# A change to a kernel

A Trainium2 kernel in raw Bass. Each change is traced through the code before it is run; then its result is given, and at the end why.

## The inputs

From the reference program:

~~~python
kernel_name = 'mk_decoder_postln_d1_seqx_r8_f287f1'
~~~

The reference program's inputs, by name, type and shape:

~~~text
x: float32 [32, 64, 128]
ctx_1024: float32 [32, 64, 128]
L0_attn_wq_sem: float32 [128, 64]
L0_attn_wk_sem: float32 [128, 64]
L0_attn_wq_geo: float32 [128, 64]
L0_attn_wk_geo: float32 [128, 64]
L0_attn_wv: float32 [128, 128]
L0_attn_wo: float32 [128, 128]
L0_attn_k_sem_null: float32 [64]
L0_attn_k_geo_null: float32 [64]
L0_attn_v_null: float32 [128]
L0_xattn_Wq: float32 [128, 128]
L0_xattn_bq: float32 [128]
L0_xattn_Wk: float32 [128, 128]
L0_xattn_bk: float32 [128]
L0_xattn_Wv: float32 [128, 128]
L0_xattn_bv: float32 [128]
L0_xattn_Wo: float32 [128, 128]
L0_xattn_bo: float32 [128]
L0_ffn_W1: float32 [8, 128, 512]
L0_ffn_b1: float32 [8, 512]
L0_ffn_W2: float32 [8, 512, 128]
L0_ffn_b2: float32 [8, 128]
L0_ffn_Wr: float32 [128, 8]
L0_ffn_br: float32 [8]
~~~

## The kernel

This version passes the check below. Parts that the changes do not touch are left out, as marked.

~~~python
from contextlib import ExitStack
import numpy as np
import concourse.bass as bass
from concourse import mybir
ALU = mybir.AluOpType
ACT = mybir.ActivationFunctionType
AX = mybir.AxisListType
F32 = mybir.dt.float32
BF16 = mybir.dt.bfloat16
I32 = mybir.dt.int32
U32 = mybir.dt.uint32
P = 128
B, T, D = 32, 64, 128
H, HD = 16, 8
E, F = 8, 512
NT = B * T // P
BPT = P // T
EPS = 1e-5
STRIPS, HPS = 4, 4
FC = F // P
SLOTS = (NT * P + E * (P - 1)) // P
PAD_ROWS = NT + 1
REGION = PAD_ROWS * P
ROW = D + 2
NO_TOKEN = 1 << 20
WROW = F + FC
SCALE = 0.5
RING = 6
AHEAD = 8
PAIR = 2 * (HD + 1)
KW = T + 1
EXT = D + E
UCOLS = E + 2 * BPT * 4
CHUNK = 3
APART = 6
WIDE = D + UCOLS
CONSTS = [("ident", 128), ("cos8", 8), ("sin4", 4), ("strip_head", 4), ("causal", T),
# ... lines 38 to 44 left out
NCONST = _at
FIRST_CONSTS, SECOND_CONSTS = COL["center"][0], COL["tap_of"][0]
def routed_at(t):
    return max(t + 2, 5 + t // 2)
class Group:
    def __init__(self, n, first, size):
        self.n, self.first, self.size = n, first, size
        self.tiles, self.span = range(first, first + size), slice(first, first + size)
        self.ready = routed_at(first + size - 1)
        self.parts = (size + 1) // 2
        self.more = self.parts - 1
        self.mixed_at = self.ready + (2 if self.ready + 1 >= NT else 3)
        self.wide_before = 0
    def part(self, k):
        return slice(self.first + 2 * k, min(self.first + 2 * k + 2, self.first + self.size))
GROUPS = [Group(0, 0, 4), Group(1, 4, 4), Group(2, 8, 4), Group(3, 12, 4)]
WHOLE = GROUPS[2]
TILES_FIRST = WHOLE.first + WHOLE.size
FIRST = -(-(TILES_FIRST * P - E * (P - 1)) // P)
LATER = SLOTS - FIRST
for _g in GROUPS[1:]:
    _g.wide_before = GROUPS[_g.n - 1].wide_before + (GROUPS[_g.n - 1].parts > 1)
LAST = GROUPS[-1]
BEHIND = GROUPS[1:]
CONTEXT_AT = {2: 0, 3: 1, 4: 2, 12: 3, 13: 4, 14: 5}
def due(step, lag):
    return [g for g in GROUPS if g.ready + lag == step]
def due_mixed(step, lag):
    return [g for g in GROUPS if g.mixed_at + g.more + lag == step]
def first_mixed_in(step):
    return [g for g in GROUPS if g.mixed_at == step]
def second_mixed_in(step):
    return [g for g in GROUPS if g.more and g.mixed_at + 1 == step]
def chosen_in(step):
    return due_mixed(step, 1) if step < NT - 2 else due_mixed(step, 2) if step == NT - 1 else []
def placed_in(step):
    return [g for g in due_mixed(step, 2) if step < NT - 1]
def routed_in(step):
    return [t for t in range(APART) if routed_at(t) == step]
def decoder_layer(nc, a, out):
    with ExitStack() as ctx:
        def sb(name, shape, dt=F32):
            return ctx.enter_context(nc.sbuf_tensor(name, shape, dt))
        def sem(name):
            return ctx.enter_context(nc.semaphore(name))
        rows_dram = nc.dram_tensor("token_rows", (E * REGION + P, ROW), F32, kind="Internal").ap()
        ps = ctx.enter_context(nc.psum_tensor("ps", [P, 8, 512], F32))
# ... lines 92 to 94 left out
        zero_col, exp_first = sb("zero_col", [P, 1]), sb("exp_first", [P, 1])
        wqk, wv, wo = sb("wqk", [P, 256]), sb("wv", [P, P]), sb("wo", [P, P])
        xattn_w = sb("xattn_w", [P, 4, P])
        cols = sb("cols", [P, 5])
# ... lines 99 to 104 left out
        def const(name, parts=P):
            lo, hi = COL[name]
            return consts[0:parts, lo:hi]
        ident = const("ident")
        tri_b, ones_b = cb[:, 0:P], cb[:, P:2 * P]
        ident_b, causal_b = cb[:, 2 * P:3 * P], cb[:, 3 * P:3 * P + KW]
# ... lines 111 to 153 left out
        S = {name: sem(name) for name in """
            wqk_in consts_in center_in late_consts_in router_in weights_in wv_in cols_in vnull_in wo_in x_in0 x_in1 x_in2 x_in3 x_in4 x_in5 x_in6
            x_all_in ctxT_in ffn_in ids_in pads_made pads_in zero_made mask_ready blocks_clear blocks_zero knull_ready vnull_ready
            proj_done rope_b_done rope_done v_done qkT_ready k4_ready
            v_ready null_e_ready scored used0 used1 max_ready probsT_done probsT_ready null_v_ready attn_done attn_w attn_r
            attn_ready attnT_done attnT_ready wo_done wo_used wo_spread x_zeros stats_ready
            folds1_done folds1_ready folds2_done folds2_ready wvo_ready ctx_sums sk_done bq_ready sk_ready sk_taps_ready
# ... lines 161 to 171 left out
        X_LOADS = [(0, 1), (1, 2), (2, 3), (3, 4), (4, 8), (8, 12), (12, 16)]
        x_in = [S[f"x_in{k}"] for k, (lo, hi) in enumerate(X_LOADS) for _ in range(lo, hi)]
        class SlotValues:
            def __init__(self, eng, name, highest):
                self.regs = {n: eng.alloc_register(f"{name}{n}") for n in range(SLOTS)}
                self.eng, self.highest = eng, highest
            def load_first(self, table):
                self.eng.reg_load([self.regs[n] for n in range(FIRST)], table[0:1, 0:FIRST])
            def load_later(self, table):
                self.eng.reg_load([self.regs[n] for n in range(FIRST, SLOTS)], table[0:1, 0:LATER])
            def of(self, n):
                return nc.snap(self.regs[n], min_val=0, max_val=self.highest)
        used = [S[f"used{half}"] for half in range(2)]
        gathered = [S[f"gathered{r}"] for r in range(AHEAD)]
        w1_in = [S[f"w1_in{r}"] for r in range(RING)]
        strips_ps = ps[:, 0:STRIPS, 0:HPS * KW].rearrange("p s (h k) -> p s h k", k=KW)
        turned_ps = ps[:, 4, :]
        wo_ps, routed_ps, wide_ps = ps[:, 5, 256:384], ps[:, 5, 384:512], ps[:, 5, 256:256 + WIDE]
        attn_ps, free6 = ps[:, 6, 0:H * (HD + 1)], ps[:, 6, 144:512]
        qkT_ps, v_ps, attnT_ps = ps[:, 7, 0:256], ps[:, 7, 256:384], ps[:, 7, 384:512]
        counts_ps = ps[:, 2, 0:E]
        def proj_ps(t):
            return ps[:, {1: 6, 2: 4}.get(t, 5), 0:256]
        def alone(step):
            return step >= NT
        def mean_ps(g):
            return ps[:, 0, 0:8 * g.size] if alone(g.ready + 1) else free6[:, 272:272 + 8 * g.size]
        def mix_ps(g, k):
            n = EXT * (g.part(k).stop - g.part(k).start)
            return ps[:, 1 + k, 0:n] if alone(g.mixed_at) else free6[:, 0:n]
        def ranks_ps(g):
            return ps[:, 3, 0:E * g.size] if g in BEHIND else free6[:, 304:304 + E * g.size]
        def scale_routed(eng, ops, g):
            eng.wait_ge(S["rstd_ready"], g.n + 1)
            eng.wait_ge(S["wo_used"], g.first + g.size)
            if g.first < APART:
                eng.wait_ge(S["routed_ready"], routed_at(min(g.first + g.size, APART) - 1) - routed_at(0) + 1)
            ops.tensor_tensor(x1[:, g.span, D:], y_all[:, g.span, D:], rstd[:, 0, g.span].unsqueeze(2).to_broadcast([P, g.size, UCOLS]),
                              ALU.mult).then_inc(S["scaled_ready"], 1)
        def taps(eng, ops, g):
            eng.wait_ge(S["m_exp"], g.n + 1)
            shape = [P, g.size, 8, 8]
            ops.tensor_tensor(w_taps[:, 0:g.size, :, :], w_tok[:, g.span, :].unsqueeze(2).to_broadcast(shape),
                              const("tap_of").rearrange("p (r c) -> p r c", c=8).unsqueeze(1).to_broadcast(shape),
                              ALU.mult).then_inc(S["taps_ready"], 1)
# ... lines 217 to 228 left out
        def _(sp):
            def load_x(k):
                lo, hi = X_LOADS[k]
                sp.dma_start(xT[:, lo:hi, :], a["xT"][:, lo * P:hi * P].rearrange("d (t p) -> d t p", p=P)).then_inc(S[f"x_in{k}"], 16)
            load_x(0)
            sp.dma_start(wqk[:, :], a["wqk"]).then_inc(S["wqk_in"], 16)
            sp.dma_start(consts[:, 0:FIRST_CONSTS], a["consts"][:, 0:FIRST_CONSTS]).then_inc(S["consts_in"], 16)
            sp.dma_start(wv[:, :], a["wv"]).then_inc(S["wv_in"], 16)
# ... lines 237 to 254 left out
            def fill_region(e):
                region = rows_dram[e * REGION:(e + 1) * REGION, :].rearrange("(p k) w -> p k w", k=PAD_ROWS)
                sp.dma_start(region, pad_rows[:, :, :]).then_inc(S["pads_in"], 16)
# ... lines 258 to 263 left out
            def load_rows(n):
                if n >= AHEAD:
                    sp.wait_ge(S["gxT_done"], n - AHEAD + 1)
                sp.dma_start(g_rows[:, n, :], rows_dram[bass.ds(slot_rows.of(n), P), :]).then_inc(gathered[n % AHEAD], 16)
            def load_w1(n):
                if n >= RING:
                    sp.wait_ge(S["gel_ready"], (n - (RING - 1)) * 2)
                sp.dma_start(w1[:, n % RING, :], a["w1"][bass.ds(slot_experts.of(n) * P, P), :]).then_inc(w1_in[n % RING], 16)
# ... lines 272 to 301 left out
            def rope_add(t):
                pool.wait_ge(S["rope_b_done"], t + 1)
                r = t % 4
                ra = roped[:, r, :].rearrange("p (h c) -> p h c", c=HD)[:, :, 0:4]
                nc.gpsimd.tensor_tensor(ra, ra, rope_b[:, r, :].rearrange("p (h c) -> p h c", c=4), ALU.add).then_inc(S["rope_done"], 1)
            def k_blocks(t):
                pool.wait_ge(S["qkT_ready"], t + 1)
                r = t % 2
                src = qkT[:, r, P:2 * P].rearrange("p (b k) -> p b k", b=BPT).unsqueeze(2).to_broadcast([P, BPT, HPS, T])
                m = const("strip_head").unsqueeze(1).unsqueeze(3).to_broadcast([P, BPT, HPS, T])
                nc.gpsimd.tensor_tensor(k4[:, r, :, :, 0:T], src, m, ALU.mult).then_inc(S["k4_ready"], 1)
            def null_values(t):
                pool.wait_ge(S["null_e_ready"], t + 1)
                if t >= 2:
                    pool.wait_ge(S["attn_w"], t - 1)
                r = t % 2
                nc.gpsimd.tensor_tensor(null_v[:, r, :].rearrange("p (h w) -> p h w", w=HD + 1),
                                        null_e[:, r, :].unsqueeze(2).to_broadcast([P, H, HD + 1]),
                                        vnull[:, :].rearrange("p (h w) -> p h w", w=HD + 1), ALU.mult).then_inc(S["null_v_ready"], 1)
            def inverse_std(g):
                pool.wait_ge(S["eps_ready"], g.n + 1)
                nc.gpsimd.tensor_tensor(rstd[:, 0, g.span], var_eps[:, 0, g.span], const("minus_half")[:, g.span], ALU.pow).then_inc(S["rstd_ready"], 1)
            def second_inverse_std(g):
                pool.wait_ge(S["squared"], g.first + g.size)
                nc.gpsimd.tensor_scalar(var_eps[:, 1, g.span], square_sum[:, g.span], 1.0 / D, EPS, ALU.mult, ALU.add).then_inc(S["eps2_ready"], 1)
                pool.wait_ge(S["eps2_ready"], g.n + 1)
                nc.gpsimd.tensor_tensor(rstd[:, 1, g.span], var_eps[:, 1, g.span], const("minus_half")[:, g.span], ALU.pow).then_inc(S["rstd2_ready"], 1)
            def context_bias(c):
                pool.wait_ge(S["cw_taken"], c + 1)
                cw_c = cw[:, CHUNK * c:min(CHUNK * c + CHUNK, NT), :]
                nc.gpsimd.tensor_tensor(cw_c, cw_c, bvo[:, :].unsqueeze(1).to_broadcast(list(cw_c.shape)), ALU.add).then_inc(S["cw_ready"], 1)
            def scatter(g, tiles):
                pool.wait_ge(S["slots_ready"], g.n + 1)
                pool.wait_ge(S["gate_ready"], g.n + 1)
                pool.wait_ge(S["x2_ready"], g.first + g.size)
                for t in tiles:
                    pool.indirect_dma_start(out=rows_dram, out_offset=bass.IndirectOffsetOnAxis(ap=slots[:, t:t + 1], axis=0),
                                            in_=rows[:, t, :], in_offset=None, bounds_check=E * REGION - 1,
                                            oob_is_err=False).then_inc(S["scattered_first" if t < TILES_FIRST else "scattered"], 16)
# ... lines 341 to 377 left out
                    nc.gpsimd.tensor_copy(wo_route[:, :, 0:D], wo[:, :].unsqueeze(1).to_broadcast([P, NT - APART, D])).then_inc(S["wo_spread"], 1)
                    pool.wait_ge(S["late_consts_in"], 16)
                    pool.wait_ge(S["ids_in"], 16)
                    nc.gpsimd.tensor_copy(rows[:, :, D + 1:D + 2].bitcast(I32).squeeze(2), token_ids[:, :])
                for g in due(t, 1):
                    taps(pool, nc.gpsimd, g)
            g1, g2, g3 = BEHIND
            scatter(g1, g1.tiles[:2])
            inverse_std(g3)
            second_inverse_std(g2)
            scatter(g1, g1.tiles[2:])
            scatter(g2, g2.tiles)
            second_inverse_std(g3)
            scatter(g3, g3.tiles)
            def deviation(n):
                pool.wait_ge(S["z_eps"], n + 1)
                nc.gpsimd.tensor_tensor(z_rstd[:, n % 2, 1:2], z_rstd[:, n % 2, 0:1], const("minus_half")[:, 0:1], ALU.pow).then_inc(S["z_rs"], 1)
            def store(n):
                pool.wait_ge(S["z_ready"], n + 1)
                pool.indirect_dma_start(out=out, out_offset=bass.IndirectOffsetOnAxis(ap=g_rows[:, n, D + 1:D + 2].bitcast(U32), axis=0),
                                        in_=g_rows[:, n, 0:D], in_offset=None, bounds_check=NT * P - 1,
                                        oob_is_err=False).then_inc(S["stored"], 16)
            deviation(0)
            for n in range(SLOTS):
                if n + 1 < SLOTS:
                    deviation(n + 1)
                store(n)
        @block.tensor
        def _(pe):
            def project(t):
                pe.wait_ge(x_in[t], 16)
                if t >= 3:
                    pe.wait_ge(S["rope_b_done"], t)
                if t >= 7:
                    pe.wait_ge(S["wo_used"], t - 6)
                nc.tensor.matmul(proj_ps(t), xT[:, t, :], wqk[:, :], start=True, stop=True).then_inc(S["proj_done"], 1)
            def turn_qk(t):
                r = t % 4
                pe.wait_ge(S["rope_done"], t + 1)
                if t >= 1:
                    pe.wait_ge(S["v_ready"], t)
                if t >= 5:
                    pe.wait_ge(S["attnT_ready"], t - 4)
                nc.tensor.transpose(qkT_ps[:, 0:128], roped[:, r, 0:128], ident)
                nc.tensor.transpose(qkT_ps[:, 128:256], roped[:, r, 128:256], ident)
                for b in range(BPT):
                    for half in range(2):
                        heads = wv[:, :].rearrange("d (g two w) -> d two g w", two=2, w=HD)[:, half, :, :]
                        last = nc.tensor.matmul(v_ps[64 * half:64 * half + 64, b * T:(b + 1) * T], xT[:, t, b * T:(b + 1) * T],
                                                heads, start=True, stop=True)
                last.then_inc(S["v_done"], 1)
            def scores(t):
                r = t % 2
                if t >= 1:
                    pe.wait_ge(used[0], t)
                    pe.wait_ge(used[1], t)
                for s in range(STRIPS):
                    for b in range(BPT):
                        k = b if s < 2 else 1 - b
                        rows_k = slice(64 * k, 64 * k + 64)
                        nc.tensor.matmul(ps[b * T:(b + 1) * T, s, 0:HPS * KW], ident_b[rows_k, rows_k],
                                         causal_b[rows_k, :].unsqueeze(1).to_broadcast([T, HPS, KW]),
                                         start=True, stop=False, skip_group_check=True)
                pe.wait_ge(S["k4_ready"], t + 1)
                for s in range(STRIPS):
                    rows_s = slice(32 * s, 32 * s + 32)
                    for b in range(BPT):
                        last = nc.tensor.matmul(ps[b * T:(b + 1) * T, s, 0:HPS * KW], qkT[rows_s, r, b * T:(b + 1) * T],
                                                k4[rows_s, r, b, :, :].rearrange("p h k -> p (h k)"),
                                                start=False, stop=True, skip_group_check=True)
                last.then_inc(S["scored"], 1)
            def turn_probs(t, half):
                r = t % 2
                pe.wait_ge(used[half], t + 1)
                if t + half >= 1:
                    pe.wait_ge(S["probsT_ready"], t * 2 + half)
                for c in range(4 * half, 4 * half + 4):
                    last = nc.tensor.transpose(turned_ps[:, (c % 4) * P:(c % 4 + 1) * P], probs[:, r, c * P:(c + 1) * P], ident)
                last.then_inc(S["probsT_done"], 1)
            def mix_values(t):
                r = t % 2
                pe.wait_ge(S["probsT_ready"], t * 2 + 2)
                pe.wait_ge(S["v_ready"], t + 1)
                for c in range(8):
                    for b in range(BPT):
                        at = PAIR * (8 * b + c)
                        last = nc.tensor.matmul(ps[b * T:(b + 1) * T, 6, PAIR * c:PAIR * (c + 1)], probsT[:, r, c, b * T:(b + 1) * T],
                                                v_blocks[:, t % 4, at:at + PAIR], start=True, stop=True)
                last.then_inc(S["attn_done"], 1)
            def turn_attn(t):
                pe.wait_ge(S["attn_ready"], t + 1)
                pe.wait_ge(S["v_ready"], min(t + 5, NT))
                if t >= 1:
                    pe.wait_ge(S["attnT_ready"], t)
                nc.tensor.transpose(attnT_ps, attn[:, t % 2, :], ident).then_inc(S["attnT_done"], 1)
            def project_out(t):
                pe.wait_ge(S["attnT_ready"], t + 1)
                if t >= 1:
                    pe.wait_ge(S["wo_used"], t)
                pe.wait_ge(S["rope_b_done"], min(t + 6, NT))
                if t < APART:
                    nc.tensor.matmul(wo_ps, attnT[:, t, :], wo[:, :], start=True, stop=True).then_inc(S["wo_done"], 1)
                else:
                    pe.wait_ge(S["wo_spread"], 1)
                    pe.wait_ge(S["x_route_ready"], 1)
                    pe.wait_ge(S["a_route_ready"], 1)
                    nc.tensor.matmul(wide_ps, attnT[:, t, :], wo_route[:, t - APART, :], start=True, stop=False, skip_group_check=True)
                    nc.tensor.matmul(wide_ps[:, D:], xT[:, t, :], x_route[:, t, :], start=False, stop=True, skip_group_check=True).then_inc(S["wo_done"], 1)
            def weight_folds():
                pe.wait_ge(S["weights_in"], 48)
                pe.wait_ge(S["center_in"], 16)
                pe.wait_ge(S["cols_in"], 16)
                nc.tensor.matmul(free6[:, 0:128], xattn_w[:, 3, :], xattn_w[:, 2, :], start=True, stop=True)
                nc.tensor.matmul(free6[:, 128:256], xattn_w[:, 0, :], const("center"), start=True, stop=True)
                nc.tensor.matmul(free6[:, 256:257], xattn_w[:, 3, :], cols[:, 3:4], start=True, stop=True)
                nc.tensor.matmul(free6[:, 264:264 + E], const("center"), wr[:, :], start=True, stop=True).then_inc(S["folds1_done"], 1)
            def centered_folds():
                center_wr = consts[:, COL["center"][0]:COL["wr_room"][1]]
                pe.wait_ge(S["folds1_ready"], 4)
                nc.tensor.matmul(free6[:, 0:EXT], wvoT[:, :], center_wr, start=True, stop=True)
                nc.tensor.matmul(free6[:, EXT:2 * EXT], bvo_col[:, 0:1].to_broadcast([P, P]), center_wr, start=True, stop=True)
                nc.tensor.matmul(free6[:, 2 * EXT:2 * EXT + E], woT[:, :], const("wr_room"), start=True, stop=True).then_inc(S["folds2_done"], 1)
            def context_keys():
                pe.wait_ge(S["ctx_sums"], 4)
                pe.wait_ge(S["folds2_ready"], 2)
                nc.tensor.matmul(free6[:, 0:B], xattn_w[:, 1, :], sumT[:, :], start=True, stop=True).then_inc(S["sk_done"], 1)
            def route_of_x():
                pe.wait_ge(S["sk_taps_ready"], 1)
                nc.tensor.matmul(free6[:, 0:256], wqc[:, :], sk_taps[:, :, :].rearrange("p b c -> p (b c)"), start=True, stop=True).then_inc(S["x_route_done"], 1)
            def route_of_attn():
                pe.wait_ge(S["x_route_ready"], 1)
                nc.tensor.matmul(free6[:, 0:256], woT[:, :], x_route[:, :, E:], start=True, stop=True).then_inc(S["a_route_done"], 1)
            def query_bias():
                pe.wait_ge(S["bq_ready"], 1)
                pe.wait_ge(S["a_route_ready"], 1)
                for b in range(BPT):
                    last = nc.tensor.matmul(ps[b * T:(b + 1) * T, 6, 144:272], cols[:, 1:2].to_broadcast([P, T]),
                                            sk_taps[:, :, :].rearrange("p (t b) c -> p b t c", b=BPT)[:, b, :, :], start=True, stop=True)
                last.then_inc(S["bias_done"], 1)
            def context(c, t):
                pe.wait_ge(S["ctxT_in"], 16)
                pe.wait_ge(S["wvo_ready"], 1)
                pe.wait_ge(S["probsT_ready"], 2 * t)
                for k, i in enumerate(range(CHUNK * c, min(CHUNK * c + CHUNK, NT))):
                    last = nc.tensor.matmul(turned_ps[:, k * EXT:(k + 1) * EXT], ctxT[:, i * P:(i + 1) * P], wvo[:, :], start=True, stop=True)
                last.then_inc(S["cw_done"], 1)
            def route(step):
                pe.wait_ge(S["x_route_ready"], 1)
                pe.wait_ge(S["a_route_ready"], 1)
                for k, t in enumerate(routed_in(step)):
                    out_t = routed_ps[:, k * UCOLS:(k + 1) * UCOLS]
                    nc.tensor.matmul(out_t, attnT[:, t, :], a_route[:, t, :], start=True, stop=False)
                    last = nc.tensor.matmul(out_t, xT[:, t, :], x_route[:, t, :], start=False, stop=True)
                last.then_inc(S["routed_done"], 1)
            def means(g):
                if alone(g.ready + 1):
                    pe.wait_ge(S["m_sub"], g.n)
                pe.wait_ge(S["bias_ready"], 1)
                out_g = mean_ps(g)
                nc.tensor.matmul(out_g, ident, mean_bias[:, g.span, :].rearrange("p t c -> p (t c)"), start=True, stop=False, skip_group_check=True)
                pe.wait_ge(S["scaled_ready"], g.n + 1)
                for b in range(BPT):
                    rows_b = slice(b * T, (b + 1) * T)
                    last = nc.tensor.matmul(out_g[rows_b, :], ones_f[rows_b, :], x1[rows_b, g.span, EXT + 8 * b:EXT + 8 * b + 8],
                                            start=False, stop=True, skip_group_check=True)
                last.then_inc(S["mean_done"], 1)
            def mix_context(g, k, done):
                if alone(g.mixed_at) and k == 0:
                    pe.wait_ge(S["y2_a_ready"], g.n)
                pe.wait_ge(S["cw_ready"], -(-(g.first + g.size) // CHUNK))
                pe.wait_ge(S["circ_ready"], g.n + 1)
                for j, t in enumerate(range(g.part(k).start, g.part(k).stop)):
                    last = nc.tensor.matmul(mix_ps(g, k)[:, j * EXT:(j + 1) * EXT], circ[:, t, :], cw[:, t, :], start=True, stop=True)
                last.then_inc(S[done], 1)
            def ranks(g):
                if g in BEHIND:
                    pe.wait_ge(S["ranks_taken"], g.n)
                pe.wait_ge(S["ranks_in"], 1)
                out_g = ranks_ps(g)
                last = nc.tensor.matmul(out_g, ones_b, region_b[:, 0:E * g.size], start=True, stop=False, skip_group_check=True)
                for t in range(g.first):
                    last = nc.tensor.matmul(out_g, ones_b, onehot[:, t:t + 1, :].to_broadcast([P, g.size, E]),
                                            start=False, stop=True, skip_group_check=True)
                if g is WHOLE:
                    pe.wait_ge(S["y2_b_ready"], g.wide_before + 1)
                if g is LAST:
                    pe.wait_ge(S["y2_b_ready"], g.wide_before + 1)
                if g in (WHOLE, LAST):
                    for t in range(g.first):
                        nc.tensor.matmul(counts_ps, ones_b, onehot[:, t, :], start=(t == 0), stop=False)
                pe.wait_ge(S["onehot_ready"], g.n + 1)
                oh = onehot[:, g.span, :].rearrange("p t e -> p (t e)")
                last = nc.tensor.matmul(out_g, tri_b, oh, start=False, stop=True, skip_group_check=True)
                for s in range(1, g.size):
                    last = nc.tensor.matmul(out_g[:, E * s:], ones_b, oh[:, 0:E * (g.size - s)], start=False, stop=True, skip_group_check=True)
                last.then_inc(S["ranks_done"], 1)
                if g in (WHOLE, LAST):
                    for t in g.tiles:
                        last = nc.tensor.matmul(counts_ps, ones_b, onehot[:, t, :], start=False, stop=(t == g.tiles[-1]))
                    last.then_inc(S["counts_done"], 1)
            def sixth_bank_read(t):
                made = {0: ("folds1_ready", 4), 1: ("folds2_ready", 2), 2: ("sk_ready", 1), 3: ("x_route_ready", 1), 4: ("a_route_ready", 1),
                        5: ("bias_ready", 1)}
                if t in made:
                    name, count = made[t]
                    pe.wait_ge(S[name], count)
                if 1 <= t < NT + 1:
                    pe.wait_ge(S["attn_ready"], t)
                for g in due(t, 1):
                    pe.wait_ge(S["m_sub"], g.n + 1)
                for g in first_mixed_in(t):
                    pe.wait_ge(S["y2_a_ready"], g.n + 1)
                for g in second_mixed_in(t):
                    pe.wait_ge(S["y2_b_ready"], g.wide_before + 1)
                for g in placed_in(t):
                    pe.wait_ge(S["ranks_taken"], g.n + 1)
            pe.wait_ge(S["wqk_in"], 16)
            project(0)
            project(1)
            pe.wait_ge(S["consts_in"], 16)
            pe.wait_ge(S["wv_in"], 16)
            turn_qk(0)
            project(2)
            pe.wait_ge(S["mask_ready"], 1)
            pe.wait_ge(S["knull_ready"], 1)
            scores(0)
            turn_qk(1)
            project(3)
            turn_qk(2)
            for t in range(NT):
                if t >= 2:
                    turn_attn(t - 2)
                if t in CONTEXT_AT:
                    context(CONTEXT_AT[t], t)
                if t + 1 < NT:
                    scores(t + 1)
                if t == 0:
                    pe.wait_ge(S["rope_b_done"], 3)
                sixth_bank_read(t - 1)
                if t >= 1:
                    mix_values(t - 1)
                if t == 0:
                    weight_folds()
                if t == 1:
                    centered_folds()
                if t == 2:
                    context_keys()
                if t == 3:
                    route_of_x()
                if t == 4:
                    route_of_attn()
                if t == 5:
                    query_bias()
                for g in placed_in(t):
                    ranks(g)
                for g in second_mixed_in(t):
                    mix_context(g, 1, "mix_b_done")
                for g in first_mixed_in(t):
                    mix_context(g, 0, "mix_a_done")
                for g in due(t, 1):
                    means(g)
                if t == 2:
                    pe.wait_ge(S["wo_in"], 16)
                if routed_in(t - 1):
                    pe.wait_ge(S["routed_ready"], t - routed_at(0))
                if t in CONTEXT_AT and t + 3 >= NT:
                    pe.wait_ge(S["cw_taken"], CONTEXT_AT[t] + 1)
                if t + 3 >= NT:
                    turn_probs(t, 0)
                if t >= 2:
                    project_out(t - 2)
                if routed_in(t):
                    route(t)
                if t + 4 < NT:
                    project(t + 4)
                if t + 3 < NT:
                    if t in CONTEXT_AT:
                        pe.wait_ge(S["cw_taken"], CONTEXT_AT[t] + 1)
                    turn_probs(t, 0)
                    turn_qk(t + 3)
                turn_probs(t, 1)
            g1, g2, g3 = BEHIND
            turn_attn(NT - 2)
            sixth_bank_read(NT - 1)
            mix_values(NT - 1)
            ranks(g1)
            project_out(NT - 2)
            mix_context(g2, 0, "mix_a_done")
            turn_attn(NT - 1)
            mix_context(g2, 1, "mix_b_done")
            project_out(NT - 1)
            means(g3)
            ranks(g2)
            mix_context(g3, 0, "mix_a_done")
            pe.wait_ge(S["counts_taken"], 1)
            mix_context(g3, 1, "mix_b_done")
            ranks(g3)
            def gxT_ps(r):
                return ps[:, 4 + r, 0:P]
            def y_ps(r):
                return ps[:, 6 + r, 0:D]
            def hT_ps(r, c):
                return ps[:, 2 * r + c // 2, (c % 2) * P:(c % 2 + 1) * P]
            def turn_rows(n):
                pe.wait_ge(gathered[n % AHEAD], 16 * (n // AHEAD + 1))
                nc.tensor.transpose(gxT_ps(n % 2), g_rows[:, n, 0:D], ident).then_inc(S["gxT_done"], 1)
            def up(n):
                pe.wait_ge(S["gxT_ready"], n + 1)
                pe.wait_ge(w1_in[n % RING], (n // RING + 1) * 16)
                if n == 0:
                    pe.wait_ge(S["y2_a_ready"], LAST.n + 1)
                if n == 1:
                    pe.wait_ge(S["counts_taken"], 2)
                    pe.wait_ge(S["ranks_taken"], LAST.n + 1)
                if n >= 2:
                    pe.wait_ge(S["gel_ready"], (n - 1) * 2)
                for c in range(FC):
                    last = nc.tensor.matmul(hT_ps(n % 2, c), w1[:, n % RING, c * P:(c + 1) * P], gxT[:, n % 2, :], start=True, stop=True)
                    if c % 2 == 1:
                        last.then_inc(S["up_done"], 1)
            def down(n):
                e = experts.of(n)
                if n >= 2:
                    pe.wait_ge(S["z_a"], n - 1)
                for c in range(FC):
                    if c % 2 == 0:
                        pe.wait_ge(S["gel_ready"], n * 2 + 1 + c // 2)
                    last = nc.tensor.matmul(y_ps(n % 2), gelT[:, n % 2, c * P:(c + 1) * P], w2[:, bass.ds(e * (FC * D) + c * D, D)],
                                            start=(c == 0), stop=(c == FC - 1))
                last.then_inc(S["down_done"], 1)
            pe.wait_ge(S["ffn_in"], 32)
            pe.wait_ge(S["e_ready"], 1)
            experts = SlotValues(pe, "w2_of", E - 1)
            experts.load_first(e_first)
            turn_rows(0)
            turn_rows(1)
            up(0)
            turn_rows(2)
            for n in range(SLOTS):
                if n + 1 < SLOTS:
                    up(n + 1)
                if n + 3 < SLOTS:
                    turn_rows(n + 3)
                if n == FIRST:
                    pe.wait_ge(S["e_ready"], 2)
                    experts.load_later(e_i)
                down(n)
        @block.scalar
        def _(act):
            def copy(o, i):
                return nc.scalar.activation(o, i, ACT.Copy)
            act.wait_ge(S["zero_made"], 1)
            nc.scalar.activation(exp_first[:, :], zero_col[:, :], ACT.Exp)
            def take_probsT(t, half):
                act.wait_ge(S["probsT_done"], t * 2 + 1 + half)
                nc.scalar.activation(probsT[:, t % 2, 4 * half:4 * half + 4, :].rearrange("p a b -> p (a b)"), turned_ps,
                                     ACT.Exp, scale=SCALE).then_inc(S["probsT_ready"], 1)
            def take_attnT(t):
                act.wait_ge(S["attnT_done"], t + 1)
                copy(attnT[:, t, :], attnT_ps).then_inc(S["attnT_ready"], 1)
            def take_qv(t):
                act.wait_ge(S["v_done"], t + 1)
                copy(qkT[:, t % 2, :], qkT_ps).then_inc(S["qkT_ready"], 1)
                for half in range(2):
                    rows_h = slice(64 * half, 64 * half + 64)
                    dst = v_blocks[rows_h, t % 4, :].rearrange("p (g w) -> p g w", w=PAIR)
                    src = v_ps[rows_h, :].rearrange("p (g w) -> p g w", w=HD)
                    last = copy(dst[:, :, half * (HD + 1):half * (HD + 1) + HD], src)
                last.then_inc(S["v_ready"], 1)
            def null_weights(t):
                act.wait_ge(used[1], t + 1)
                if t >= 2:
                    act.wait_ge(S["null_v_ready"], t - 1)
                nc.scalar.activation(null_e[:, t % 2, :], probs[:, t % 2, H * T:H * T + H], ACT.Exp, scale=SCALE).then_inc(S["null_e_ready"], 1)
            def take_context(c):
                act.wait_ge(S["cw_done"], c + 1)
                tiles = slice(CHUNK * c, min(CHUNK * c + CHUNK, NT))
                n = EXT * (tiles.stop - tiles.start)
                copy(cw[:, tiles, :].rearrange("p a b -> p (a b)"), turned_ps[:, 0:n]).then_inc(S["cw_taken"], 1)
            def first_norm(g):
                act.wait_ge(S["shift_ready"], g.n + 1)
                for t in g.tiles:
                    nc.scalar.activation(x1[:, t, 0:D], y_all[:, t, 0:D], ACT.Identity, scale=rstd[:, 0, t:t + 1],
                                         bias=shift[:, t:t + 1]).then_inc(S["x1_ready"], 1)
            def square_sums(g, k, ready, count):
                act.wait_ge(S[ready], count)
                for t in range(g.part(k).start, g.part(k).stop):
                    nc.scalar.activation(rows[:, t, 0:D], y2[:, t, 0:D], ACT.Square, accum_out=square_sum[:, t:t + 1]).then_inc(S["squared"], 1)
            def second_norm(g):
                act.wait_ge(S["rstd2_ready"], g.n + 1)
                for t in g.tiles:
                    nc.scalar.activation(rows[:, t, 0:D], y2[:, t, 0:D], ACT.Identity, scale=rstd[:, 1, t:t + 1]).then_inc(S["x2_ready"], 1)
            def exp_means(g):
                act.wait_ge(S["m_sub"], g.n + 1)
                nc.scalar.activation(w_tok[:, g.span, :], w_tok[:, g.span, :], ACT.Exp).then_inc(S["m_exp"], 1)
            def exp_logits(g):
                act.wait_ge(S["lmin_ready"], g.n + 1)
                for t in g.tiles:
                    nc.scalar.activation(lex[:, t, :], lg[:, t, :], ACT.Exp, scale=-1.0, bias=lmin[:, t:t + 1],
                                         accum_out=lsum[:, t:t + 1]).then_inc(S["lex_ready"], 1)
            act.wait_ge(S["blocks_zero"], 1)
            take_qv(0)
            take_qv(1)
            null_weights(0)
            take_qv(2)
            for t in range(NT):
                if t >= 2:
                    take_attnT(t - 2)
                for g in placed_in(t):
                    exp_logits(g)
                if t in CONTEXT_AT:
                    take_context(CONTEXT_AT[t])
                take_probsT(t, 0)
                if t + 3 < NT:
                    take_qv(t + 3)
                take_probsT(t, 1)
                if t + 1 < NT:
                    null_weights(t + 1)
                for g in due(t, 1):
                    exp_means(g)
                for g in due(t, 2):
                    if t < NT - 1:
                        first_norm(g)
                for g in due_mixed(t, 1):
                    second_norm(g)
                for g in first_mixed_in(t):
                    square_sums(g, 0, "y2_a_ready", g.n + 1)
                for g in second_mixed_in(t):
                    square_sums(g, 1, "y2_b_ready", g.wide_before + 1)
            g1, g2, g3 = BEHIND
            take_attnT(NT - 2)
            exp_logits(g1)
            first_norm(g2)
            take_attnT(NT - 1)
            square_sums(g2, 0, "y2_a_ready", g2.n + 1)
            square_sums(g2, 1, "y2_b_ready", g2.wide_before + 1)
            exp_means(g3)
            exp_logits(g2)
            second_norm(g2)
            first_norm(g3)
            square_sums(g3, 0, "y2_a_ready", g3.n + 1)
            square_sums(g3, 1, "y2_b_ready", g3.wide_before + 1)
            second_norm(g3)
            exp_logits(g3)
            nc.scalar.activation(gelu_first[:, :], zero_col[:, :], ACT.Gelu)
            def take_rows(n):
                act.wait_ge(S["gxT_done"], n + 1)
                copy(gxT[:, n % 2, :], ps[:, 4 + n % 2, 0:P]).then_inc(S["gxT_ready"], 1)
            def gelu(n):
                for c in range(FC):
                    if c % 2 == 0:
                        act.wait_ge(S["up_done"], n * 2 + 1 + c // 2)
                    last = nc.scalar.activation(gelT[:, n % 2, c * P:(c + 1) * P], ps[:, 2 * (n % 2) + c // 2, (c % 2) * P:(c % 2 + 1) * P],
                                                ACT.Gelu, bias=w1[:, n % RING, F + c:F + c + 1])
                    if c % 2 == 1:
                        last.then_inc(S["gel_ready"], 1)
            take_rows(0)
            take_rows(1)
            gelu(0)
            take_rows(2)
            for n in range(SLOTS):
                if n + 1 < SLOTS:
                    gelu(n + 1)
                if n + 3 < SLOTS:
                    take_rows(n + 3)
        @block.vector
        def _(dve):
            v = nc.vector
            route_step = [0]
            def chained(ins, name="route"):
                route_step[0] += 1
                ins.then_inc(S["route"], 1)
                dve.wait_ge(S["route"], route_step[0])
            def rope(t):
                r = t % 4
                dve.wait_ge(S["proj_done"], t + 1)
                main = proj_ps(t).rearrange("p (h c) -> p h c", c=HD)
                ra = roped[:, r, :].rearrange("p (h c) -> p h c", c=HD)
                rb = rope_b[:, r, :].rearrange("p (h c) -> p h c", c=4)
                v.tensor_tensor(ra, main, const("cos8").unsqueeze(1).to_broadcast([P, 2 * H, HD]), ALU.mult)
                for a in (0, 2):
                    last = v.tensor_tensor(rb[:, :, a:a + 2], main[:, :, 2 - a:4 - a],
                                           const("sin4")[:, a:a + 2].unsqueeze(1).to_broadcast([P, 2 * H, 2]), ALU.mult)
                last.then_inc(S["rope_b_done"], 1)
            def subtract_max(t):
                r = t % 2
                dve.wait_ge(S["scored"], t + 1)
                v.tensor_reduce(row_max[:, r, :].rearrange("p (s h) -> p s h", h=HPS), strips_ps, AX.X, ALU.max).then_inc(S["max_ready"], 1)
                if t >= 2:
                    dve.wait_ge(S["null_e_ready"], t - 1)
                dve.wait_ge(S["max_ready"], t + 1)
                for half in range(2):
                    if half == 1:
                        v.tensor_tensor(probs[:, r, H * T:H * T + H].rearrange("p (s h) -> p s h", h=HPS), strips_ps[:, :, :, T],
                                        row_max[:, r, :].rearrange("p (s h) -> p s h", h=HPS), ALU.subtract)
                    top = row_max[:, r, 8 * half:8 * half + 8].rearrange("p (s h) -> p s h", h=HPS)
                    v.tensor_tensor(probs[:, r, 512 * half:512 * half + 512].rearrange("p (s h k) -> p s h k", h=HPS, k=T),
                                    strips_ps[:, 2 * half:2 * half + 2, :, 0:T], top.unsqueeze(3).to_broadcast([P, 2, HPS, T]),
                                    ALU.subtract).then_inc(used[half], 1)
            def normalize(t):
                r = t % 2
# ... lines 879 to 887 left out
            def residual(t):
                dve.wait_ge(S["wo_done"], t + 1)
                dve.wait_ge(S["proj_done"], min(t + 7, NT))
                width = D if t < APART else WIDE
                v.tensor_tensor(y_all[:, t, 0:width], wide_ps[:, 0:width], x_all[:, t, 0:width], ALU.add).then_inc(S["wo_used"], 1)
                dve.wait_ge(S["wo_used"], t + 1)
                v.bn_stats(stats[:, t, :], y_all[:, t, 0:D]).then_inc(S["stats_ready"], 1)
# ... lines 895 to 902 left out
            rope(0)
            v.tensor_copy(ident_b, ident)
            v.memset(causal_b[:, T:KW], 0.0)
            v.tensor_copy(causal_b[:, 0:T], const("causal")).then_inc(S["mask_ready"], 1)
# ... lines 907 to 916 left out
            def weight_folds():
                dve.wait_ge(S["folds1_done"], 1)
                dve.wait_ge(S["cols_in"], 16)
                v.tensor_copy(wvoT[:, :], free6[:, 0:128]).then_inc(S["folds1_ready"], 1)
                v.tensor_copy(wqc[:, :], free6[:, 128:256]).then_inc(S["folds1_ready"], 1)
                v.tensor_tensor(bvo_col[:, :], free6[:, 256:257], cols[:, 4:5], ALU.add).then_inc(S["folds1_ready"], 1)
                v.tensor_scalar(const("wr_room"), free6[:, 264:264 + E], -1.0, None, ALU.mult).then_inc(S["folds1_ready"], 1)
            def centered_folds():
                dve.wait_ge(S["folds2_done"], 1)
                dve.wait_ge(S["folds1_ready"], 4)
                v.tensor_copy(wvo[:, :], free6[:, 0:EXT])
                v.tensor_copy(bvo[:, :], free6[:, EXT:2 * EXT]).then_inc(S["wvo_ready"], 1)
                v.tensor_copy(a_route[:, :, 0:E], free6[:, 2 * EXT:2 * EXT + E].unsqueeze(1).to_broadcast([P, APART, E]))
                v.tensor_copy(wo_route[:, :, D:D + E], free6[:, 2 * EXT:2 * EXT + E].unsqueeze(1).to_broadcast([P, NT - APART, E])).then_inc(S["folds2_ready"], 1)
                v.tensor_copy(x_route[:, :, 0:E], const("wr_room").unsqueeze(1).to_broadcast([P, NT, E])).then_inc(S["folds2_ready"], 1)
            def context_sums(c):
                span = slice(c * B // 4, (c + 1) * B // 4)
                dve.wait_ge(S["ctxT_in"], 16)
                v.tensor_reduce(sumT[:, span], ctxT[:, :].rearrange("p (b k) -> p b k", k=T)[:, span, :], AX.X, ALU.add).then_inc(S["ctx_sums"], 1)
            def context_keys():
                v.tensor_scalar(cols[:, 1:3], cols[:, 1:3], float(T), None, ALU.mult).then_inc(S["bq_ready"], 1)
                dve.wait_ge(S["bq_ready"], 1)
                dve.wait_ge(S["sk_done"], 1)
                v.tensor_scalar(skT[:, :], free6[:, 0:B], cols[:, 2:3], 1.0 / (H * T), ALU.add, ALU.mult).then_inc(S["sk_ready"], 1)
                dve.wait_ge(S["sk_ready"], 1)
                v.tensor_tensor(sk_taps[:, :, :], skT[:, :].unsqueeze(2).to_broadcast([P, B, 8]),
                                const("chan8").unsqueeze(1).to_broadcast([P, B, 8]), ALU.mult).then_inc(S["sk_taps_ready"], 1)
            def route_of_x():
                dve.wait_ge(S["x_route_done"], 1)
                v.tensor_copy(x_route[:, :, E:], free6[:, 0:256].rearrange("p (t c) -> p t c", c=16)).then_inc(S["x_route_ready"], 1)
            def route_of_attn():
                dve.wait_ge(S["a_route_done"], 1)
                keys = free6[:, 0:256].rearrange("p (t c) -> p t c", c=16)
                v.tensor_copy(a_route[:, :, E:], keys[:, 0:APART, :])
                v.tensor_copy(wo_route[:, :, D + E:], keys[:, APART:, :]).then_inc(S["a_route_ready"], 1)
            def query_bias():
                dve.wait_ge(S["bias_done"], 1)
                v.tensor_copy(mean_bias[:, :, :], free6[:, 0:128].rearrange("p (t c) -> p t c", c=8)).then_inc(S["bias_ready"], 1)
            def take_routed(t):
                tiles = routed_in(t)
                v.tensor_copy(y_all[:, tiles[0]:tiles[-1] + 1, D:], routed_ps[:, 0:UCOLS * len(tiles)].rearrange("p (t c) -> p t c", c=UCOLS)).then_inc(S["routed_ready"], 1)
            def variance(g):
                dve.wait_ge(S["stats_ready"], g.first + g.size)
                for t in g.tiles:
                    v.bn_aggr(mv[:, t, :], stats[:, t, :]).then_inc(S["agg_ready"], 1)
                dve.wait_ge(S["agg_ready"], g.first + g.size)
                v.tensor_scalar(var_eps[:, 0, g.span], mv[:, g.span, 1], EPS, None, ALU.add).then_inc(S["eps_ready"], 1)
            def shifts(g):
                dve.wait_ge(S["rstd_ready"], g.n + 1)
                v.scalar_tensor_tensor(shift[:, g.span], mv[:, g.span, 0], -1.0, rstd[:, 0, g.span], ALU.mult, ALU.mult).then_inc(S["shift_ready"], 1)
            def subtract_mean_max(g):
                dve.wait_ge(S["mean_done"], g.n + 1)
                mean = mean_ps(g).rearrange("p (t c) -> p t c", c=8)
                v.tensor_reduce(w_max[:, g.span], mean, AX.X, ALU.max).then_inc(S["m_max"], 1)
                dve.wait_ge(S["m_max"], g.n + 1)
                v.tensor_tensor(w_tok[:, g.span, :], mean, w_max[:, g.span].unsqueeze(2).to_broadcast([P, g.size, 8]),
                                ALU.subtract).then_inc(S["m_sub"], 1)
            def weight_sums(g):
                dve.wait_ge(S["m_exp"], g.n + 1)
                v.tensor_reduce(w_sum[:, g.span], w_tok[:, g.span, :], AX.X, ALU.add).then_inc(S["m_sum"], 1)
                dve.wait_ge(S["m_sum"], g.n + 1)
                v.reciprocal(w_rec[:, g.span], w_sum[:, g.span]).then_inc(S["m_rec"], 1)
            def permute(g):
                dve.wait_ge(S["taps_ready"], g.n + 1)
                v.tensor_reduce(w_perm[:, g.span, :], w_taps[:, 0:g.size, :, :], AX.X, ALU.add).then_inc(S["perm_ready"], 1)
            def second_sum(g, k, done, count, ready):
                dve.wait_ge(S[done], count)
                dve.wait_ge(S["x1_ready"], g.part(k).stop)
                dve.wait_ge(S["scaled_ready"], g.n + 1)
                tiles = g.part(k)
                v.tensor_tensor(y2[:, tiles, :], mix_ps(g, k).rearrange("p (t d) -> p t d", d=EXT), x1[:, tiles, 0:EXT],
                                ALU.add).then_inc(S[ready], 1)
            def logits(g):
                shape, lg_g = [P, g.size, E], lg[:, g.span, :]
                dve.wait_ge(S["rstd2_ready"], g.n + 1)
                v.tensor_tensor(lg_g, y2[:, g.span, D:EXT], rstd[:, 1, g.span].unsqueeze(2).to_broadcast(shape), ALU.mult).then_inc(S["lg_ready"], 1)
                dve.wait_ge(S["lg_ready"], 2 * g.n + 1)
                v.tensor_tensor(lg_g, lg_g, br_bc[:, :].unsqueeze(1).to_broadcast(shape), ALU.subtract).then_inc(S["lg_ready"], 1)
                dve.wait_ge(S["lg_ready"], 2 * g.n + 2)
                v.tensor_reduce(lmin[:, g.span], lg_g, AX.X, ALU.min).then_inc(S["lmin_ready"], 1)
# ... lines 997 to 1006 left out
            def gates(g):
                dve.wait_ge(S["lex_ready"], g.first + g.size)
                v.reciprocal(rows[:, g.span, D:D + 1].squeeze(2), lsum[:, g.span]).then_inc(S["gate_ready"], 1)
            def place(g):
                dve.wait_ge(S["ranks_done"], g.n + 1)
                v.tensor_tensor(slot_f[:, g.span, :], ranks_ps(g).rearrange("p (t e) -> p t e", e=E), onehot[:, g.span, :], ALU.mult).then_inc(S["ranks_taken"], 1)
                dve.wait_ge(S["ranks_taken"], g.n + 1)
                v.tensor_reduce(slots[:, g.span], slot_f[:, g.span, :], AX.X, ALU.max).then_inc(S["slots_ready"], 1)
# ... lines 1015 to 1039 left out
            def experts_of(n, ends_from, expert, counted):
                shape = [P, n, E]
                chained(v.tensor_tensor(ge[:, 0:n, :], ends_from, end_t[:, :].unsqueeze(1).to_broadcast(shape), ALU.is_ge))
                v.tensor_reduce(e_f[:, 0:n], ge[:, 0:n, :], AX.X, ALU.add).then_inc(S["ef_ready"], 1)
                dve.wait_ge(S["ef_ready"], counted)
                v.tensor_scalar(expert, e_f[:, 0:n], float(E - 1), None, ALU.min).then_inc(S["e_ready"], 1)
            def rows_of(n, first_row, at):
                shape = [P, n, E]
                chained(v.tensor_tensor(jumps[:, 0:n, :], ge[:, 0:n, :], jump[:, :].unsqueeze(1).to_broadcast(shape), ALU.mult))
                chained(v.tensor_reduce(row_f[:, 0:n], jumps[:, 0:n, :], AX.X, ALU.add))
                chained(v.tensor_tensor(row_f[:, 0:n], row_f[:, 0:n], first_row, ALU.add))
                v.tensor_scalar(at, row_f[:, 0:n], float(E * REGION), None, ALU.min).then_inc(S["row_at_ready"], 1)
            def first_tiles():
                tiles_of(1, const("thresholds")[:, 1:TILES_FIRST + 1], ALU.is_ge)
            def first_experts():
                experts_of(FIRST, const("slot_j")[:, 0:FIRST].unsqueeze(2).to_broadcast([P, FIRST, E]), e_first[:, :], 1)
            def first_rows():
                rows_of(FIRST, const("slot_row")[:, 0:FIRST], row_first[:, :])
# ... lines 1058 to 1065 left out
            def later_slots():
                tiles_of(2, const("thresholds"), ALU.is_gt)
                experts_of(LATER, later_from[:, :, :], e_i[:, :], 2)
                rows_of(LATER, later_row[:, :], row_at[:, :])
# ... lines 1070 to 1078 left out
                    v.tensor_copy(tri_b, const("earlier"))
# ... lines 1080 to 1166 left out
            def combine(n):
                r = n % 2
                e = experts.of(n)
                if n >= 2:
                    dve.wait_ge(S["z_ready"], n - 1)
                dve.wait_ge(S["down_done"], n + 1)
                v.tensor_tensor(z[:, r, :], ps[:, 6 + r, 0:D], b2_bc[:, bass.ds(e * D, D)], ALU.add).then_inc(S["z_a"], 1)
                dve.wait_ge(S["z_a"], n + 1)
                dve.wait_ge(gathered[n % AHEAD], 16 * (n // AHEAD + 1))
                v.scalar_tensor_tensor(z[:, r, :], z[:, r, :], g_rows[:, n, D:D + 1], g_rows[:, n, 0:D], ALU.mult, ALU.add).then_inc(S["z_sum"], 1)
            def finish(n):
                r = n % 2
                dve.wait_ge(S["z_rs"], n + 1)
                v.tensor_scalar(g_rows[:, n, 0:D], z[:, r, :], z_mv[:, r, 0:1], z_rstd[:, r, 1:2], ALU.subtract, ALU.mult).then_inc(S["z_ready"], 1)
# ... lines 1181 to 1201 left out
def shape_constants():
    c = {}
    p = np.arange(P)
    c["ident"] = np.eye(P)
    ang = (p % T).astype(np.float32)[:, None] * (1.0 / 10000.0 ** (np.arange(0, 4, 2, dtype=np.float32) / 4)).astype(np.float32)[None]
    cos, sin = np.cos(ang), np.sin(ang)
# ... lines 1208 to 1227 left out
def kernel(**inputs):
# ... lines 1229 to 1232 left out
    L = "L0_attn_"
    def headed(geo, sem):
        return np.concatenate([geo.reshape(-1, H, 4), sem.reshape(-1, H, 4)], 2).reshape(-1, P)
    f32, ids = shape_constants()
    A = "L0_xattn_"
    M = "L0_ffn_"
    knull = headed(g[L + "k_geo_null"][None], g[L + "k_sem_null"][None])[0]
    arrays = {
        "consts": f32, "token_ids": ids,
        "x": x, "xT": x.T, "ctxT": g["ctx_1024"].reshape(B * T, D).T,
        "wqk": np.concatenate([headed(g[L + "wq_geo"], g[L + "wq_sem"]), headed(g[L + "wk_geo"], g[L + "wk_sem"])], 1),
        "wv": g[L + "wv"], "wo": g[L + "wo"], "v_null": g[L + "v_null"],
        "cols": np.stack([knull, g[A + "bq"], g[A + "bk"], g[A + "bv"], g[A + "bo"]], 1),
# ... lines 1246 to 1253 left out
    aps = {k: nc.dram_tensor("in_" + k, v.shape, mybir.dt.from_np(v.dtype), kind="ExternalInput").ap() for k, v in arrays.items()}
    out = nc.dram_tensor("out_0", (B * T, D), F32, kind="ExternalOutput").ap()
# ... lines 1256 to 1259 left out
~~~

## The check

Each version is built for the chip and then run in the instruction-level simulator with its race detector on. The run must end, and the outputs must be finite and agree with the reference within bounds. A version can fail by a data race, a semaphore race, a deadlock, NaN or inf, wrong values, a read of memory that it has not written, or a refusal by the build. The simulator fills memory that was never written with NaN and refuses most reads of bytes that still belong to an earlier tile.

## Change 1, to the kernel above

~~~diff
--- before.py
+++ after.py
@@ -575,6 +575,10 @@
                     for t in g.tiles:
                         last = nc.tensor.matmul(counts_ps, ones_b, onehot[:, t, :], start=False, stop=(t == g.tiles[-1]))
                     last.then_inc(S["counts_done"], 1)
+            def unread(n):
+                pe.wait_ge(S["v_ready"], NT)
+                for k in range(n):
+                    nc.tensor.matmul(qkT_ps[:, 128:256], ident, wqk[:, 0:128], start=True, stop=True)
             def sixth_bank_read(t):
                 made = {0: ("folds1_ready", 4), 1: ("folds2_ready", 2), 2: ("sk_ready", 1), 3: ("x_route_ready", 1), 4: ("a_route_ready", 1),
                         5: ("bias_ready", 1)}
@@ -614,6 +618,8 @@
                 if t == 0:
                     pe.wait_ge(S["rope_b_done"], 3)
                 sixth_bank_read(t - 1)
+                if t == NT - 1:
+                    unread(1)
                 if t >= 1:
                     mix_values(t - 1)
                 if t == 0:
@@ -655,10 +661,13 @@
                         pe.wait_ge(S["cw_taken"], CONTEXT_AT[t] + 1)
                     turn_probs(t, 0)
                     turn_qk(t + 3)
+                if t + 3 >= NT:
+                    unread(1)
                 turn_probs(t, 1)
             g1, g2, g3 = BEHIND
             turn_attn(NT - 2)
             sixth_bank_read(NT - 1)
+            unread(2)
             mix_values(NT - 1)
             ranks(g1)
             project_out(NT - 2)
@@ -666,12 +675,17 @@
             turn_attn(NT - 1)
             mix_context(g2, 1, "mix_b_done")
             project_out(NT - 1)
+            unread(9)
             means(g3)
+            unread(7)
             ranks(g2)
+            unread(7)
             mix_context(g3, 0, "mix_a_done")
             pe.wait_ge(S["counts_taken"], 1)
             mix_context(g3, 1, "mix_b_done")
+            unread(15)
             ranks(g3)
+            unread(3)
             def gxT_ps(r):
                 return ps[:, 4 + r, 0:P]
             def y_ps(r):
~~~

### Trace

**Step 1. The diff, hunk by hunk.**
- Hunk 1 defines `unread(n)`: a wait `v_ready >= NT`, then n matmuls of `ident` by `wqk[:, 0:128]` into `qkT_ps[:, 128:256]`, with `start=True, stop=True` and no increment.
- Hunk 2 calls `unread(1)` at t == NT-1, after `sixth_bank_read(t - 1)` and before `mix_values(t - 1)`.
- Hunk 3 calls `unread(1)` for t + 3 >= NT, before `turn_probs(t, 1)`, and `unread(2)` after `sixth_bank_read(NT - 1)`.
- Hunk 4 calls `unread` with 9, 7, 7, 15 and 3 around the last means, ranks and mixes.
- Sizes: NT = 32*64/128 = 16. `qkT_ps` is `ps[:, 7, 0:256]`, so the target is bank 7, columns 128 to 255, on all 128 partitions.

**Step 2. Operands and bounds.** `ident` is a [128, 128] fp32 constant in SBUF and `wqk` is [P, 256] fp32 in SBUF. The output is 128 fp32 columns inside one bank. `project(0)` already follows `pe.wait_ge(S["wqk_in"], 16)`, and `consts_in` was waited for before `turn_qk(0)`; both waits precede every `unread` on the same queue. The printed writer into `consts` is the one that fills `wr_room`, not `ident`. Nothing unwritten is read.

**Step 3. Can the wait `v_ready >= 16` hang?** The sixteenth increment comes from `take_qv(15)`, which ACT issues at its t = 12 and which needs `turn_qk(15)`. PE issues `turn_qk(15)` at t = 12 (t + 3 = 15). The first `unread` is at t = 13, later on PE. On ACT, `take_qv(15)` stands before `take_probsT(12, 1)` and needs nothing from PE's t = 13. The wait is met, and PE already had it in `turn_attn(11)` at t = 13, as `min(11 + 5, 16)`.

**Step 4. Are live bytes or accumulate bits in bank 7 spoiled?** Columns 128 to 255 last held the k half of `qkT_ps` for tile 15. `take_qv(15)` copies `qkT_ps` before its `v_ready` increment, so `v_ready = 16` shows that those columns have been taken. The Trainium skill, on PSUM, says that a first matmul clears the written bits of the whole 2 KiB bank, not the data. Open accumulation in bank 7 would be needed for harm: `attnT_ps` is written by a single transpose, and `y_ps(1)` is used only in `down(1)` and later, after the last `unread(3)`, starting with `start=(c == 0)`. No sum is open there. Values are therefore unaffected by the clear.

**Step 5. Who else touches bank 7 in the tail?** `attnT_ps` is `ps[:, 7, 384:512]`, the same bank on the same partitions. `turn_attn(t)` writes it on PE, and ACT's `take_attnT(t)` reads it by `copy(attnT[:, t, :], attnT_ps).then_inc(S["attnT_ready"], 1)`. The Trainium skill's PSUM page says that a TensorE write and a ScalarE read in one bank and quadrant at once collide even at disjoint columns, and that the hardware does not arbitrate. So each `unread` has to be ordered against `take_attnT`. The earlier code does order its other bank-7 writer: `turn_qk(t)` has `pe.wait_ge(S["attnT_ready"], t - 4)`, which in loop trip i is `attnT_ready >= i - 1`, so tile i - 2 has been taken. `unread` carries no such wait; `v_ready` counts only the qk/v copies.

**Step 6. Calls that are covered by neighbours.** In the hunk 3 loop calls, t = 13, 14, 15, `project_out(t - 2)` stands earlier in the same trip and waits `attnT_ready >= t - 1`, which covers `take_attnT(t - 2)`, the latest one started. For t = 13: `turn_attn(11)`, then `attnT_ready >= 12`, then `unread(1)`. These are ordered. `unread(9)` follows `project_out(15)`, which waits `attnT_ready >= 16`; ACT has then finished every `take_attnT`. The later calls (7, 7, 15, 3) inherit that, and the FFN use of bank 7 is by PE itself through `down(1)`, with DVE reading only after `down_done`. Those places close.

**Step 7. The call at t = 15, before `mix_values(14)`.** PE order: `turn_attn(13)` writes `attnT_ps` and raises `attnT_done` to 14; 15 is not in `CONTEXT_AT`; `scores(16)` is skipped; then `sixth_bank_read(14)`; then `unread(1)`.
- `sixth_bank_read(14)` waits `attn_ready >= 14`, already waited for inside `turn_attn(13)`.
- Groups are ready at 6, 9, 13, 17, so `due(14, 1)` gives g2: `m_sub >= 3`. That is a DVE count resting on `means(g2)`, issued at t = 14, and `scaled_ready`, resting on `wo_used >= 12`.
- Mixed steps are 9, 12, 16, 19, so no other wait applies.

Does any of these follow `take_attnT(13)`? `m_sub` does not need `attnT_ready = 14` in the printed lines. `attnT_ready >= 14` is first waited for in `project_out(13)`, which comes after this `unread`. So the write to bank 7 and ACT's read for tile 13 are unordered here.

**Step 8. The call `unread(2)` after the loop.** PE order: `turn_attn(NT - 2)`, `sixth_bank_read(15)`, `unread(2)`. In `sixth_bank_read(15)` the only wait is `attn_ready >= 15`, and `turn_attn(14)` has just waited for that same value; `due(15, 1)`, `first_mixed_in(15)`, `second_mixed_in(15)` and `placed_in(15)` are all empty. `v_ready >= 16` is long met. So the two matmuls run directly behind the transpose whose completion starts `take_attnT(14)` on ACT. The wait `attnT_ready >= 15` comes only in `project_out(14)`, after `mix_values(15)` and `ranks(g1)`.

**Step 9. Could ACT's side order it instead?** `take_attnT(t)` has only `act.wait_ge(S["attnT_done"], t + 1)`, raised by the transpose before the `unread`, and `unread` increments nothing. PE's in-order completion does not help, because the read is triggered by the earlier instruction. The contrast is `residual`, whose `proj_done` wait makes DVE stay off bank 5 until a later PE write has finished; no such wait exists here. The body of `sixth_bank_written` is left out, but it is not called on the printed PE or ACT path between these lines.

**Step 10. Weighing.** There is no hang, no illegal operand and no changed value from the bytes themselves. What stays open is the bank 7 conflict: the PE write of columns 128 to 255 against the ACT read of columns 384 to 511, at t = 15 and again after the loop, where not a single wait separates them. The second place exists on every schedule; the first is reached earlier. The forecast is a data race reported as a PSUM bank conflict in bank 7.

Verdict before the run: it fails with a data race (chance of passing: 9 in 100).

### Result

The version failed with a data race.

~~~text
PsumBankConflict: PSUM bank conflict (core 0): Activation READ(ps) and the earlier PE WRITE(ps) both use PSUM bank 7, partitions 0-31, and nothing orders them: the earlier instruction is PE instruction #811 and engine Activation is only synchronized with PE instructions through #810.
Prior Instruction I-2115 :  PE Matmult wait:S[v_ready]>=16 out=[dt.float32@ps_set+3712:[[4096, 128], [1, 128]]] in=[dt.float32@wqk_set:[[256, 128], [1, 128]], dt.float32@consts_set:[[830, 128], [1, 128]]] start_tensor_calc=True stop_tensor_calc=True tile_size=(128, 128) tile_position=(0, 0) 
Current Instruction I-3578 : ACT Activation wait:S[attnT_done]>=14 out=[dt.float32@attnT_set+1664:[[2048, 128], [1, 128]]] in=[dt.float32@ps_set+3968:[[4096, 128], [1, 128]], 0, 1, 0] func=ActivationFunctionType.Copy  update:S[attnT_ready]++1
~~~

## Trying a fix

Step 7 found it: PE #811 is the `unread(1)` matmul at t = 15 (offset 3712, column 128), and I-3578, waiting `attnT_done` >= 14, is `take_attnT(13)` (3968, column 384). Step 8's `unread(2)` repeats it. Each needs `attnT_ready` first: 14, then 15.

~~~diff
--- before.py
+++ after.py
@@ -620,4 +620,5 @@
                 sixth_bank_read(t - 1)
                 if t == NT - 1:
+                    pe.wait_ge(S["attnT_ready"], t - 1)
                     unread(1)
                 if t >= 1:
@@ -668,4 +669,5 @@
             turn_attn(NT - 2)
             sixth_bank_read(NT - 1)
+            pe.wait_ge(S["attnT_ready"], NT - 1)
             unread(2)
             mix_values(NT - 1)
~~~

Each wait places the filler writes after the latest started `take_attnT`; the next ACT read of bank 7 waits for a later transpose. The risk is a hang. For 15, ACT needs only probabilities already issued by PE. For 14, ACT first passes `second_norm(g1)`, whose Pool side is partly left out; nothing printed there needs `mix_values(14)`. The other `unread` calls already follow `project_out` waits, so passing is likely. Chance of passing: 90 in 100.

The patched version passed the check.

The pass confirms that the `attnT_ready` counts 14 and 15 order both calls without a hang; the patched version was not run on a chip. The patch cures the fault and keeps every `unread` matmul in its place. It gives up PE's freedom to start `mix_values(14)`, and later `mix_values(15)` and `ranks(g1)`, before ACT's copy ends. No run tested either hunk alone, and the printed code shows no other place to mend.

## Why change 1 failed

The rule comes from the PSUM page of the Trainium skill: a TensorE write and a ScalarE read on one bank and quadrant have to be ordered, whichever columns they touch. Before the change, `turn_qk` and the next `turn_attn` kept it by waiting on `attnT_ready`; the wait for `v_ready >= 16` vouches for the copies of q, k and v and for what ACT did before them, not for `take_attnT(13)` or `take_attnT(14)`.

A chip could be harmed where the two accesses overlap in time: that page measures the collision even at disjoint columns, with wrong data for the reader (not run here).

The trace in hindsight. Step 7 decided it, and step 5 supplied the bank rule. Step 2 calls the `wr_room` write the printed writer into `consts` and passes over the printed load by `sp.dma_start`, which the `consts_in` wait it names covers. Step 8's second place was not reached by the failing run; the patched version adds a wait there too, so its pass does not test that place alone. The pass also supports step 6: the loop calls and the later 9, 7, 7, 15 and 3 are unchanged and are not refused. Step 9's aside on a left-out `sixth_bank_written` is unsupported, for no printed line has that name; it is not needed either, since the message confirms that nothing orders the pair.

To carry over. When an added matmul writes a spare part of a PSUM bank, list every other engine's reads and writes in that bank on the quadrants that the matmul writes, whatever their columns, and check that each is ordered against the matmul, by a wait before the matmul or by that engine's wait for the matmul.
